# A change to a kernel

A Trainium2 kernel in Tile. Each change is traced through the code before it is run; then its result is given, and at the end why.

## The inputs

From the reference program:

~~~python
kernel_name = 'mk_seq_preln_d1_jaxref_r4_9ed6d1'
_drawn_inputs = setup_inputs
def setup_inputs(seed: int=0):
    np.random.seed(seed)
    _w = jnp.asarray
    def _L0_attn_setup():
        import jax, jax.numpy as jnp
        import numpy as np
        DIM = 256
        HEADS = 16
        DIM_HEAD = 64
        DIM_INNER = HEADS * DIM_HEAD
        def rms_norm(x, gamma):
            eps = 1e-12
            norm = jnp.maximum(jnp.linalg.norm(x, axis=-1, keepdims=True), eps)
            return x / norm * x.shape[-1] ** 0.5 * (gamma + 1.0)
        key = jax.random.key(seed)
        k1, k2, k3 = jax.random.split(key, 3)
        x = jax.random.normal(k1, (2, 512, DIM), dtype=jnp.float32)
        gamma = jnp.zeros((DIM,), dtype=jnp.float32)
        w_qkv = jax.random.normal(k2, (DIM, DIM_INNER * 3), dtype=jnp.float32) * DIM ** (-0.5)
        w_out = jax.random.normal(k3, (DIM_INNER, DIM), dtype=jnp.float32) * DIM_INNER ** (-0.5)
        return {'x': x, 'gamma': gamma, 'w_qkv': w_qkv, 'w_out': w_out}
    _L0_attn_in = _L0_attn_setup()
    def _L0_ffn_setup():
        import jax, jax.numpy as jnp
        import numpy as np
        NUM_EXPERTS = 8
        TOP_K = 2
        key = jax.random.key(seed)
        ks = jax.random.split(key, 4)
        B, S, H, F = (4, 1024, 256, 1024)
        x = jax.random.normal(ks[0], (B, S, H), dtype=jnp.float32)
        router_w = jax.random.normal(ks[1], (H, NUM_EXPERTS), dtype=jnp.float32) * 0.02
        w1 = jax.random.normal(ks[2], (H, F), dtype=jnp.float32) * 0.02
        b1 = jnp.zeros((F,), dtype=jnp.float32)
        w2 = jax.random.normal(ks[3], (F, H), dtype=jnp.float32) * 0.02
        b2 = jnp.zeros((H,), dtype=jnp.float32)
        return {'x': x, 'router_w': router_w, 'w1': w1, 'b1': b1, 'w2': w2, 'b2': b2}
    _L0_ffn_in = _L0_ffn_setup()
    _d = {'L0_attn_x': _L0_attn_in['x'], 'L0_attn_gamma': _L0_attn_in['gamma'], 'L0_attn_w_qkv': _L0_attn_in['w_qkv'], 'L0_attn_w_out': _L0_attn_in['w_out'], 'L0_ffn_router_w': _L0_ffn_in['router_w'], 'L0_ffn_w1': _L0_ffn_in['w1'], 'L0_ffn_b1': _L0_ffn_in['b1'], 'L0_ffn_w2': _L0_ffn_in['w2'], 'L0_ffn_b2': _L0_ffn_in['b2']}
    _x0 = _d['L0_attn_x']
    _d['L0_attn_x'] = jax.random.normal(jax.random.fold_in(jax.random.key(seed), 1), (8, 512, 256), dtype=_x0.dtype)
    del _x0
    return _d
def setup_inputs(seed=0):
    import zlib
    import numpy as np
    out = dict(_drawn_inputs(seed))
    spreads = {'L0_attn_gamma': (0.0, 0.416), 'L0_ffn_b1': (0.0, 0.1), 'L0_ffn_b2': (0.0, 0.1)}
    factors = {'L0_ffn_router_w': 8.0}
    for name, (base, spread) in spreads.items():
        noise = np.random.default_rng([zlib.crc32(name.encode()), seed]).standard_normal(out[name].shape)
        drawn = base * np.exp(spread * noise) if base else spread * noise
        out[name] = jnp.asarray(drawn.astype(out[name].dtype))
    for name, factor in factors.items():
        out[name] = (out[name] * factor).astype(out[name].dtype)
    return out
~~~

## The kernel

This version passes the check below.

~~~python
from contextlib import ExitStack
from math import log
import concourse.bass as bass
import concourse.tile as tile
from concourse import mybir
from concourse.bass import ts
from concourse.masks import make_identity
from concourse._compat import with_exitstack
F32 = mybir.dt.float32
F32R = mybir.dt.float32r
F16 = mybir.dt.float16
U32 = mybir.dt.uint32
AF = mybir.ActivationFunctionType
ALU = mybir.AluOpType
AX = mybir.AxisListType
PSUM = bass.MemoryType.PSUM
DRAM = bass.MemoryType.DRAM
HEADS = 16
DH = 64
LN_EPS = 1e-5
NORM_EPS = 1e-12
P = 128
KEEP = False
PIN = 127
FREE = 3
V1 = 4
WARM = 40
FIRST, LAST_FIRST, SECOND = (9.5, 10.5, 11.5, 12), (12.5, 13.5, 14, 14.5), (2, 3.5, 4, 5.5)
V_LOW, V_HIGH = (-2.5, -1.5, -1, 0), (1.5, 6, 7, 8)
YT = 8
SUMS, SC, NX, RT = (7, 7.5, 8, 8.5), 9, 10, 11.5
L1 = 5
S1 = 0
LX, LW, LV, LB, F2 = 6, 4, 1, 21, 5
RING = 4
SHIFT = 10
VW = 130
class Ordered:
    def __init__(self, tc, engine, on=False):
        self.tc, self.engine, self.on, self.last = tc, engine, on, None
    def __getattr__(self, name):
        method = getattr(self.engine, name)
        def issue(*args, **kw):
            i = method(*args, **kw)
            if self.on:
                if self.last is not None:
                    self.tc.add_manual_dep(
                        i.ins, self.last.name,
                        mybir.DependencyInfo(
                            mybir.DependencyClass.NoSync, mybir.DependencyReason.DATA
                        ),
                        reason="order",
                    )
                self.last = i.ins
            return i
        return issue
class Core:
    def __init__(self, tc):
        nc = tc.nc
        self.tensor = Ordered(tc, nc.tensor, True)
        self.vector, self.scalar = Ordered(tc, nc.vector), Ordered(tc, nc.scalar)
        self.gpsimd, self.sync = Ordered(tc, nc.gpsimd), Ordered(tc, nc.sync)
    def keep_order(self, on):
        for e in (self.vector, self.scalar, self.gpsimd, self.sync):
            e.on = on
@with_exitstack
def preln_block(
    ctx: ExitStack,
    tc: tile.TileContext,
    x: bass.AP,
    gamma: bass.AP,
    w_qkv: bass.AP,
    w_out: bass.AP,
    router_w: bass.AP,
    w1: bass.AP,
    b1: bass.AP,
    w2: bass.AP,
    b2: bass.AP,
    out: bass.AP,
):
    nc = Core(tc)
    nc.keep_order(True)
    B, S, D = x.shape
    INNER = HEADS * DH
    NE = router_w.shape[1]
    NF = w1.shape[1] // P
    NT = S // P
    NC = D // P
    NP = HEADS // 2
    NTA = B * NT
    const = ctx.enter_context(tc.tile_pool(name="const", bufs=1))
    stat = ctx.enter_context(tc.tile_pool(name="stat", bufs=1))
    tiny = ctx.enter_context(tc.tile_pool(name="tiny", bufs=3))
    stage = ctx.enter_context(tc.tile_pool(name="stage", bufs=6))
    dram = ctx.enter_context(tc.tile_pool(name="dram", bufs=1, space=DRAM))
    xr = x.rearrange("b (t p) d -> b p t d", p=P)
    outr = out.rearrange("b (t p) d -> b p t d", p=P)
    xs = {}
    def load_x(b, queues=(nc.sync,)):
        xs[b] = const.tile([P, NT, D], F32, tag="x", name=f"x{b}", bufs=2)
        for i, q in enumerate(queues):
            rows = ts(i, NT // len(queues))
            q.dma_start(out=xs[b][:, rows, :], in_=xr[b][:, rows, :])
    def staged(name, src, eng, shape=(NC, 512)):
        t = stage.tile([P, *shape], F32, tag="stage", name=name)
        eng.dma_start(out=t, in_=src)
        return t
    wqkv_r = w_qkv.rearrange("(c p) f -> p c f", p=P)
    load_x(0, (nc.sync, nc.scalar))
    gam = const.tile([P, NC], F32, name="gam")
    nc.sync.dma_start(out=gam, in_=gamma.rearrange("(c p) -> p c", p=P))
    raw = {}
    for name, off, eng in (
        ("q0", 0, nc.scalar), ("k0", INNER, nc.sync), ("v0", 2 * INNER, nc.sync),
        ("v1", 2 * INNER + 512, nc.sync), ("q1", 512, nc.sync), ("k1", INNER + 512, nc.sync),
    ):
        raw[name] = staged(f"w_{name}", wqkv_r[:, :, off : off + 512], eng)
    load_x(1)
    w_r = const.tile([P, NC, NE], F32, name="w_r")
    b_1 = const.tile([P, NF], F32, name="b_1")
    b_2 = const.tile([P, D], F32, name="b_2")
    def load_small():
        nc.sync.dma_start(out=w_r, in_=router_w.rearrange("(c p) e -> p c e", p=P))
        nc.sync.dma_start(out=b_1, in_=b1.rearrange("(c p) -> p c", p=P))
        nc.sync.dma_start(out=b_2, in_=b2.partition_broadcast(P))
    ident = const.tile([P, P], F32, name="ident")
    make_identity(tc.nc, ident)
    halves = const.tile([P, 2, NT], F32, name="halves")
    nc.vector.memset(halves[:, 0, :], -0.5)
    nc.vector.memset(halves[:, 1, :], 0.5)
    ones = const.tile([P, P], F32R, name="ones")
    nc.vector.memset(ones.bitcast(F32), 1.0)
    gam1 = const.tile([P, NC], F32, name="gam1")
    first = const.tile([P, 1], F32, name="first")
    cold = const.tile([P, 256], F16, name="cold")
    nc.gpsimd.memset(cold, 0.0)
    nc.scalar.activation(first, ones[:, 0:1].bitcast(F32), AF.Exp)
    wqk = [const.tile([P, NC, HEADS, P], F32R, tag=f"big{i}", name=f"wqk{i}") for i in range(2)]
    wr = const.tile([P, NC, 2 * NE], F32R, name="wr")
    def split(hi, lo, src, eng):
        nc.scalar.copy(hi, src)
        return lambda: eng.tensor_tensor(lo, src, hi.bitcast(F32), ALU.subtract)
    def part_qk(n, half, c):
        hs, cs = slice(half * 8, half * 8 + 8), ts("qk".index(n), DH)
        src = raw[f"{n}{half}"].rearrange("p c (h e) -> p c h e", e=DH)[:, c]
        return wqk[0][:, c, hs, cs], wqk[1][:, c, hs, cs], src
    x2d = [dram.tile([P, NT, D], F32, tag=f"x2_{b}", name=f"x2_{b}") for b in range(B)]
    yTd = [dram.tile([P, NC, 2, S], F32, tag=f"yT_{b}", name=f"yT_{b}") for b in range(B)]
    comb = stat.tile([P, B, NT], F32, name="comb")
    with ExitStack() as att:
        work = att.enter_context(tc.tile_pool(name="work", bufs=1))
        e_p = att.enter_context(tc.tile_pool(name="e", bufs=4))
        hl_p = att.enter_context(tc.tile_pool(name="hl", bufs=2))
        o_p = att.enter_context(tc.tile_pool(name="o", bufs=2))
        ps_a = att.enter_context(tc.tile_pool(name="ps_a", bufs=2, space=PSUM))
        ps_s = att.enter_context(tc.tile_pool(name="ps_s", bufs=2, space=PSUM))
        ps_o = att.enter_context(tc.tile_pool(name="ps_o", bufs=1, space=PSUM))
        ps_m = att.enter_context(tc.tile_pool(name="ps_m", bufs=3, space=PSUM))
        def ring(name):
            return [work.tile([P, S], F32R, tag=f"{name}{r}", name=f"{name}{r}") for r in range(RING)]
        KK, QQ, K1, QL = ring("KK"), ring("QQ"), ring("K1"), ring("QL")
        VT = [work.tile([P, HEADS, VW], F16, tag=f"VT{r}", name=f"VT{r}") for r in range(2 * NT)]
        wv = [work.tile([P, NC, INNER], F32R, tag=f"wv{i}", name=f"wv{i}") for i in range(2)]
        wo = [work.tile([P, NP, D], F32R, tag=f"wo{i}", name=f"wo{i}") for i in range(2)]
        MX = [work.tile([P, 32], F32, tag=f"MX{r}", name=f"MX{r}") for r in range(3)]
        xnT, O, OT, po, hl = {}, {}, {}, {}, {}
        def bank(name):
            return ps_m.tile([P, S], F32, tag="pm", name=name)
        scales, wsq = {}, {}
        def square_wv(c, j):
            if j not in wsq:
                wsq[j] = stage.tile([P, NC, 512], F32R, tag="stage", name=f"wsq{j}")
            nc.scalar.activation(
                wsq[j][:, c, :], raw[f"v{j}"][:, c, :], AF.Square, scale=gam1[:, c : c + 1]
            )
        def sum_wv(j):
            pn = bank(f"pn{j}")
            for i in range(4):
                for c in range(NC):
                    nc.tensor.matmul(
                        pn[:, 2 * i : 2 * i + 2], wsq[j][:, c, ts(i, P)], ones[:, 0:2],
                        start=(c == 0 and i == 0), stop=(c == NC - 1), skip_group_check=True,
                    )
            return None, lambda: find_scales(j, pn[:, 0:8].rearrange("p (i two) -> p i two", two=2))
        def find_scales(j, pn):
            v = nc.vector
            n2 = stat.tile([P, 4], F32, name=f"n2_{j}")
            v.tensor_scalar(n2, pn[:, :, 0], 1e-30, 1e36, ALU.max, ALU.min)
            u = stat.tile([P, 4], U32, name=f"u_{j}")
            v.tensor_scalar(u, n2.bitcast(U32), 23, None, ALU.logical_shift_right)
            v.tensor_scalar(u, u, 3, None, ALU.add)
            v.tensor_scalar(u, u, 1, None, ALU.logical_shift_right)
            s = stat.tile([P, 4], U32, name=f"s_{j}")
            v.tensor_scalar(s, u, -1, 202, ALU.mult, ALU.add)
            si = stat.tile([P, 4], U32, name=f"si_{j}")
            v.tensor_scalar(si, u, 52, None, ALU.add)
            v.tensor_scalar(s, s, 23, None, ALU.logical_shift_left)
            v.tensor_scalar(si, si, 23, None, ALU.logical_shift_left)
            scales[j] = s.bitcast(F32), si.bitcast(F32)
        diag = {}
        def place_scales(j):
            diag[j] = stage.tile([P, 4, P], F32R, tag="stage", name=f"dg{j}")
            for i in range(4):
                nc.scalar.activation(
                    diag[j][:, i, :], ident, AF.Copy, scale=scales[j][0][:, i : i + 1]
                )
        def spread_scales(j):
            ps = bank(f"ps{j}")
            for i in range(4):
                nc.tensor.matmul(ps[:, ts(i, P)], ones, diag[j][:, i, :], start=True, stop=True)
            return None, lambda: [scale_wv(c, j, ps) for c in range(NC)]
        def scale_wv(c, j, ps):
            rv = raw[f"v{j}"][:, c, :]
            nc.vector.tensor_tensor(rv, rv, ps, ALU.mult)
        def split_wv(c, j, eng):
            cols = ts(j, 512)
            return split(wv[0][:, c, cols], wv[1][:, c, cols], raw[f"v{j}"][:, c, :], eng)
        raw_o = {}
        def load_wo(j):
            wo_r = w_out.rearrange("(c p) d -> p c d", p=P)
            raw_o[j] = staged(f"w_o{j}", wo_r[:, ts(j, 4), :], nc.sync, (4, D))
        def split_wo(k):
            t = raw_o[k // 4][:, k % 4, :]
            nc.vector.tensor_scalar(t, t, scales[k // 4][1][:, k % 4 : k % 4 + 1], None, ALU.mult)
            return split(wo[0][:, k, :], wo[1][:, k, :], t, nc.vector)
        def split_wr():
            hi, lo = wr[:, :, 0:NE], wr[:, :, NE : 2 * NE]
            return split(hi, lo, w_r, nc.vector)
        norm1, norm2 = {}, {}
        def new_norm(norm, b, tag):
            norm[b] = [tiny.tile([P, NT], F32, tag=f"{n}{tag}", name=n) for n in ("nm", "ssq")]
        def square(nm, ssq, xt, t):
            sq = e_p.tile([P, D], F32, tag="e", name="sq")
            c = slice(t, t + 1)
            nc.scalar.activation(sq, xt[:, t, :], AF.Square, bias=nm[:, c], accum_out=ssq[:, c])
        def sums1(b, ts_):
            if b not in norm1:
                new_norm(norm1, b, 1)
            nm = norm1[b][0][:, ts_]
            nc.vector.tensor_reduce(nm, xs[b][:, ts_, :], AX.X, ALU.add)
            nc.vector.tensor_scalar_mul(nm, nm, -1.0 / D)
        def scale1(b):
            ssq = norm1[b][1]
            t = tiny.tile([P, 2, NT], F32, tag="pow1", name="pow1")
            nc.vector.tensor_scalar(t[:, 0, :], ssq, 1.0 / D, LN_EPS, ALU.mult, ALU.add)
            nc.vector.tensor_scalar_max(t[:, 1, :], ssq, 1e-30)
            nc.gpsimd.tensor_tensor(t, t, halves, ALU.pow)
            norm1[b] += [t[:, 1, :], t[:, 0, :]]
        def scale1_length(b):
            norm, rstd = norm1[b][2:]
            nc.vector.tensor_mul(norm, norm, rstd)
        def scale1_floor(b):
            nc.vector.tensor_scalar_max(norm1[b][2], norm1[b][2], NORM_EPS)
        def scale1_invert(b):
            nc.vector.reciprocal(norm1[b][2], norm1[b][2])
        def scale1_product(b):
            norm, rstd = norm1[b][2:]
            nc.vector.scalar_tensor_tensor(norm, rstd, float(D) ** 0.5, norm, ALU.mult, ALU.mult)
        SCALE1 = (scale1, scale1_length, scale1_floor, scale1_invert, scale1_product)
        xn = {}
        def normalize(norm, b, t, tag):
            if t == 0:
                xn[tag, b] = work.tile([P, NT, D], F32, tag="xn", name=f"{tag}{b}")
            nm, _, sc = norm[b][:3]
            c = slice(t, t + 1)
            nc.vector.tensor_scalar(
                xn[tag, b][:, t, :], xs[b][:, t, :], nm[:, c], sc[:, c], ALU.add, ALU.mult
            )
        def transpose_x(b, c):
            if c == 0:
                xnT[b] = work.tile([P, NC, 2, S], F32R, tag="xnT", name=f"xnT{b}")
            pt = bank("pt")
            for t in range(NT):
                nc.tensor.transpose(pt[:, ts(t, P)], xn["x", b][:, t, ts(c, P)], ident)
            g = gam1[:, c : c + 1]
            hi, lo = xnT[b][:, c, 0, :], xnT[b][:, c, 1, :]
            return (
                lambda: nc.scalar.activation(hi, pt, AF.Copy, scale=g),
                lambda: nc.vector.scalar_tensor_tensor(
                    lo, pt, g, hi.bitcast(F32), ALU.mult, ALU.subtract
                ),
            )
        PARTS = ((0, 0), (1, 0), (0, 1))
        def make_v(b, t, j):
            pm = bank("pv")
            k = 0
            for c in range(NC):
                for i, m in PARTS:
                    nc.tensor.matmul(
                        pm, xnT[b][:, c, i, ts(t, P)], wv[m][:, c, ts(j, 512)],
                        start=(k == 0), stop=(k == 3 * NC - 1),
                    )
                    k += 1
            vt = VT[(b % 2) * NT + t][:, 8 * j : 8 * j + 8, :]
            src = pm.rearrange("p (h e) -> p h e", e=DH)
            return (
                lambda: nc.scalar.copy(vt[:, :, 0:DH], src),
                lambda: nc.vector.tensor_tensor(
                    vt[:, :, DH + 2 : VW], src, vt[:, :, 0:DH], ALU.subtract
                ),
            )
        def qkv(g):
            b, h = divmod(g, HEADS)
            pm = bank("pqk")
            k = 0
            for c in range(NC):
                for i, m in PARTS:
                    nc.tensor.matmul(
                        pm, wqk[m][:, c, h, :], xnT[b][:, c, i, :],
                        start=(k == 0), stop=(k == 3 * NC - 1),
                    )
                    k += 1
            r = g % RING
            kk, qq, k1, ql = KK[r], QQ[r], K1[r], QL[r]
            def copy(dst, src):
                nc.sync.dma_start(out=dst.bitcast(F32), in_=src.bitcast(F32))
            def high():
                nc.scalar.copy(kk, pm)
                copy(qq[0:DH, :], kk[0:DH, :])
                copy(qq[DH:P, :], kk[0:DH, :])
                copy(k1[0:DH, :], kk[DH:P, :])
            def low():
                nc.vector.tensor_tensor(ql, pm, kk.bitcast(F32), ALU.subtract)
                copy(kk[0:DH, :], ql[DH:P, :])
            return high, low
        def find_max(g, t):
            r = g % RING
            pa = ps_a.tile([P, S], F32, tag="pa", name="pa")
            if g < 2:
                q, k = QQ[r][0:DH], K1[r][0:DH, :]
            else:
                q, k = QQ[r], KK[r]
            nc.tensor.matmul(pa, q[:, ts(t, P)], k, start=True, stop=True)
            mx = MX[g % len(MX)]
            return lambda: nc.vector.tensor_reduce(
                mx[:, t : t + 1], pa, AX.X, ALU.max, negate=True
            )
        def place_max(g):
            mt = tiny.tile([32, P], F32, tag="mt", name=f"mt{g}")
            for i in range(4):
                nc.vector.transpose(mt[:, ts(i, 32)], MX[g % len(MX)][ts(i, 32), :])
            nc.vector.tensor_scalar_add(mt[0:NT, :], mt[0:NT, :], SHIFT * log(2.0) * DH**0.5)
            dst = QL[g % RING][DH : DH + 1, :].bitcast(F32)
            nc.sync.dma_start(out=dst.rearrange("o (t q) -> o t q", t=NT), in_=mt[0:NT, :])
        def scores(g, c):
            r = g % RING
            ps = ps_s.tile([P, S], F32, tag="ps", name="ps")
            nc.tensor.matmul(ps, KK[r][:, ts(c, P)], QQ[r], start=True, stop=False)
            nc.tensor.matmul(
                ps, K1[r][0 : DH + 1, ts(c, P)], QL[r][0 : DH + 1, :], start=False, stop=True
            )
            if c == 0:
                hl[g] = [
                    hl_p.tile([P, NT, S], F16, tag=f"e{i}", name=f"e{i}_{g}") for i in range(2)
                ]
            hi, lo = hl[g][0][:, c, :], hl[g][1][:, c, :]
            e = e_p.tile([P, S], F32, tag="e", name="e")
            def exp():
                nc.scalar.activation(e, ps, AF.Exp, scale=DH**-0.5)
                nc.scalar.activation(hi, ps, AF.Exp, scale=DH**-0.5)
            return exp, lambda eng: eng.tensor_tensor(lo, e, hi, ALU.subtract)
        def weigh(g, c):
            b, h = divmod(g, HEADS)
            if c == 0:
                po[g] = ps_o.tile([P, NT, P], F32, tag="po", name=f"po{g}")
            hi, lo = hl[g]
            v = VT[(b % 2) * NT + c][:, h, :]
            for t in range(NT):
                last = c == NT - 1 and t == NT - 1
                for a, w, n in ((hi, v[:, 0 : DH + 1], DH + 1), (hi, v[:, DH + 2 : VW], DH),
                                (lo, v[:, 0 : DH + 1], DH + 1)):
                    nc.tensor.matmul(
                        po[g][:, t, 0:n], a[:, c, ts(t, P)], w,
                        start=(c == 0 and t == 0 and a is hi and n == DH + 1),
                        stop=(last and a is lo), skip_group_check=True,
                    )
        def divide(g):
            h = g % HEADS
            hl.pop(g)
            rden = tiny.tile([P, NT, 1], F32, tag="rden", name="rden")
            nc.vector.reciprocal(rden, po[g][:, :, DH : DH + 1])
            if h % 2 == 0:
                O[g // 2] = o_p.tile([P, NT, P], F32, tag="O", name=f"O{g // 2}")
            nc.vector.tensor_tensor(
                O[g // 2][:, :, ts(h % 2, DH)], po.pop(g)[:, :, 0:DH],
                rden.to_broadcast([P, NT, DH]), ALU.mult,
            )
        def transpose_o(p):
            pt = bank("pot")
            for t in range(NT):
                nc.tensor.transpose(pt[:, ts(t, P)], O[p][:, t, :], ident)
            O.pop(p)
            OT[p] = stage.tile([P, 2, S], F32R, tag="stage", name=f"OT{p}")
            hi, lo = OT[p][:, 0, :], OT[p][:, 1, :]
            return (
                lambda: nc.scalar.copy(hi, pt),
                lambda: nc.vector.tensor_tensor(lo, pt, hi.bitcast(F32), ALU.subtract),
            )
        def project(b, half, t):
            pm = bank("pp")
            k = 0
            for p in range(half * NP // 2, (half + 1) * NP // 2):
                o = OT[b * NP + p]
                for i, m in PARTS:
                    nc.tensor.matmul(
                        pm[:, :D], o[:, i, ts(t, P)], wo[m][:, p, :],
                        start=(k == 0), stop=(k == 3 * NP // 2 - 1),
                    )
                    k += 1
            xt = xs[b][:, t, :]
            if half == 0:
                return None, lambda: nc.vector.tensor_tensor(xt, pm[:, :D], xt, ALU.add)
            if t == 0:
                new_norm(norm2, b, 2)
            nm = norm2[b][0][:, t : t + 1]
            def add():
                nc.vector.scalar_tensor_tensor(
                    xt, pm[:, :D], 1.0, xt, ALU.mult, ALU.add, accum_out=nm
                )
                nc.sync.dma_start(out=x2d[b][:, t, :], in_=xt)
                nc.vector.tensor_scalar_mul(nm, nm, -1.0 / D)
            return None, add
        def square1(b, t):
            square(*norm1[b][:2], xs[b], t)
        def square2(b, t):
            square(*norm2[b][:2], xs[b], t)
        def scale2(b):
            t = tiny.tile([P, NT], F32, tag="pow2", name="pow2")
            nc.vector.tensor_scalar(t, norm2[b][1], 1.0 / D, LN_EPS, ALU.mult, ALU.add)
            nc.gpsimd.tensor_tensor(t, t, halves[:, 0, :], ALU.pow)
            norm2[b].append(t)
        yTs, lgT = {}, {}
        def transpose_y(b, c):
            py = bank("py")
            for t in range(NT):
                nc.tensor.transpose(py[:, ts(t, P)], xn["y", b][:, t, ts(c, P)], ident)
            yT = stage.tile([P, 2, S], F32R, tag="stage", name=f"yT{b}_{c}")
            yTs[b, c] = yT
            hi, lo = yT[:, 0, :], yT[:, 1, :]
            def high():
                nc.scalar.copy(hi, py)
                nc.sync.dma_start(out=yTd[b][:, c, 0], in_=hi.bitcast(F32))
            def low():
                nc.vector.tensor_tensor(lo, py, hi.bitcast(F32), ALU.subtract)
                nc.sync.dma_start(out=yTd[b][:, c, 1], in_=lo.bitcast(F32))
            return high, low
        def router_logits(b):
            pl = bank("pl")
            for c in range(NC):
                yT = yTs.pop((b, c))
                nc.tensor.matmul(
                    pl[0 : 2 * NE, :], wr[:, c, :], yT[:, 0, :],
                    start=(c == 0), stop=False, skip_group_check=True,
                )
                nc.tensor.matmul(
                    pl[0:NE, :], wr[:, c, 0:NE], yT[:, 1, :],
                    start=False, stop=(c == NC - 1), skip_group_check=True,
                )
            lgT[b] = e_p.tile([2 * NE, S], F32, tag="e", name="lgT")
            return lambda: nc.scalar.copy(lgT[b], pl[0 : 2 * NE, :]), None
        def transpose_logits(b):
            pr = bank("pr")
            for t in range(NT):
                nc.tensor.transpose(
                    pr[:, ts(t, 2 * NE)], lgT[b][:, ts(t, P)], ident[0 : 2 * NE, 0 : 2 * NE]
                )
            lg = tiny.tile([P, NT, 2 * NE], F32, tag="lg", name="lg")
            lgs[b] = lg
            return None, lambda: nc.vector.tensor_copy(lg, pr[:, 0 : NT * 2 * NE])
        lgs = {}
        def route(b):
            prob = tiny.tile([P, NT, NE], F32, tag="prob", name="prob")
            one = tiny.tile([P, NT, 1], F32, tag="one", name="one")
            best = tiny.tile([P, NT, 8], F32, tag="best", name="best")
            tops, v = best[:, :, 0:2], nc.vector
            ones8 = one.to_broadcast([P, NT, NE])
            def best_of(t):
                v.max(best[:, t, :], prob[:, t, :])
            return [
                lambda: v.tensor_tensor(
                    prob, lgs[b][:, :, 0:NE], lgs[b][:, :, NE : 2 * NE], ALU.add
                ),
                lambda: v.tensor_reduce(one, prob, AX.X, ALU.max),
                lambda: v.tensor_tensor(prob, prob, ones8, ALU.subtract),
                lambda: nc.scalar.activation(prob, prob, AF.Exp),
                lambda: v.tensor_reduce(one, prob, AX.X, ALU.add),
                lambda: v.reciprocal(one, one),
                lambda: v.tensor_tensor(prob, prob, ones8, ALU.mult),
                lambda: [best_of(t) for t in range(NT)],
                lambda: v.tensor_reduce(one, tops, AX.X, ALU.add),
                lambda: v.reciprocal(one, one),
                lambda: v.tensor_tensor(tops, tops, one.to_broadcast([P, NT, 2]), ALU.mult),
                lambda: v.tensor_reduce(comb[:, b, :], tops, AX.X, ALU.add),
            ]
        def both(fn, *args):
            for part in fn(*args):
                if part is not None:
                    part()
        warm = bank("warm")
        for i in range(WARM):
            nc.tensor.matmul(warm[:, 0:256], cold[:, 0:P], cold, start=True, stop=True)
        for r in range(len(MX)):
            nc.gpsimd.memset(MX[r], 0.0)
        for r in range(RING):
            nc.gpsimd.memset(K1[r][DH : DH + 1, :].bitcast(F32), 1.0)
        for r in range(2 * NT):
            nc.gpsimd.memset(VT[r][:, :, DH : DH + 2], 1.0)
        for t in range(NT):
            sums1(0, slice(t, t + 1))
            square(*norm1[0], xs[0], t)
        nc.vector.tensor_scalar_add(gam1, gam, 1.0)
        scale1(0)
        lows = [split(*part_qk("q", 0, c), nc.vector) for c in range(NC)]
        lows += [split(*part_qk("k", 0, c), nc.gpsimd) for c in range(NC)]
        for low in lows:
            low()
        for fn in SCALE1[1:]:
            fn(0)
        for t in range(NT):
            normalize(norm1, 0, t, "x")
        for c in range(NC):
            square_wv(c, 0)
        parts = [transpose_x(0, c) for c in range(NC)]
        for high, _ in parts:
            high()
        for _, low in parts:
            low()
        _, scales0 = sum_wv(0)
        high0, low0 = qkv(0)
        scales0()
        for t in range(NT):
            sums1(1, slice(t, t + 1))
        high1, low1 = qkv(1)
        high0()
        place_scales(0)
        low0()
        _, scale0 = spread_scales(0)
        high1()
        for t in range(NT):
            square1(1, t)
        high2, low2 = qkv(2)
        low1()
        scale0()
        lows = [split_wv(c, 0, (nc.vector, nc.gpsimd)[c]) for c in range(NC)]
        for low in lows:
            low()
        maxes = [find_max(0, t) for t in range(2)]
        v0 = make_v(0, 0, 0)
        high2()
        maxes[0]()
        maxes[1]()
        maxes = [find_max(0, t) for t in range(2, NT)]
        v1 = make_v(0, 1, 0)
        v0[0]()
        maxes[0]()
        maxes[1]()
        place_max(0)
        low2()
        v0[1]()
        max0 = find_max(1, 0)
        v2 = make_v(0, 2, 0)
        v1[0]()
        max0()
        v1[1]()
        max1 = find_max(1, 1)
        v3 = make_v(0, 3, 0)
        v2[0]()
        max1()
        v2[1]()
        max3 = find_max(1, 2)
        for c in range(NC):
            square_wv(c, 1)
        units = {}
        def at(slot, pos, fn, *args):
            units.setdefault((slot, pos), []).append((fn, args))
        bits = ([], [])
        def bit(row, slot, fn, *args):
            bits[row].append((slot, fn, args))
        held = []
        def take(s, n=1):
            last = held[:]
            held.clear()
            for row in bits:
                for _ in range(n):
                    if row and row[0][0] <= s:
                        _, fn, args = row.pop(0)
                        rest = fn(*args)
                        if rest:
                            held.append(rest)
            for rest in last:
                rest()
        routes = {}
        def route_step(b, k):
            if k == 0:
                routes[b] = route(b)
            routes[b][k]()
        NH = B * HEADS
        for b in range(B):
            s0 = b * HEADS
            for p in range(NP - (b == B - 1)):
                at(s0 + 2 * p + 3, "a", transpose_o, b * NP + p)
            for t, slot in enumerate(FIRST if b < B - 1 else LAST_FIRST):
                at(s0 + slot // 1, "ab"[slot % 1 > 0], project, b, 0, t)
            for t in range(NT):
                if b > 0:
                    slot = V_LOW[t]
                    at(s0 + slot // 1, "ab"[slot % 1 > 0], make_v, b, t, 0)
                slot = V_HIGH[t] if b else V1 + t + 0.5
                at(s0 + slot // 1, "ab"[slot % 1 > 0], make_v, b, t, 1)
            if b + 1 < B:
                for t, slot in enumerate(SECOND):
                    at(s0 + 16 + slot // 1, "ab"[slot % 1 > 0], project, b, 1, t)
                    bit(1, s0 + 16 + slot + 0.5, square2, b, t)
                n = s0 + 16.5 + SECOND[-1]
                bit(1, n, scale2, b)
                for t in range(NT):
                    bit(1, n, normalize, norm2, b, t, "y")
                if b + 2 < B:
                    bit(1, s0 + LB, load_x, b + 2)
                for c in range(NC):
                    at(s0 + 16 + YT + c, "ba"[c], transpose_y, b, c)
                at(s0 + 16 + YT + 1, "b", router_logits, b)
                at(s0 + 16 + YT + 3, "a", transpose_logits, b)
                for k in range(12):
                    bit(1, s0 + 16 + RT, route_step, b, k)
                for t in range(NT if b else 0):
                    bit(0, s0 + SUMS[t], sums1, b + 1, slice(t, t + 1))
                    bit(0, s0 + SUMS[t], square1, b + 1, t)
                for fn in SCALE1:
                    bit(0, s0 + (SC if b else L1), fn, b + 1)
                for t in range(NT):
                    bit(0, s0 + (NX if b else L1), normalize, norm1, b + 1, t, "x")
                for c in range(NC):
                    at(s0 + 12, "ab"[c], transpose_x, b + 1, c)
        def run(slot, pos):
            later = []
            for fn, args in units.pop((slot, pos), []):
                parts = fn(*args)
                if parts:
                    later.append(parts)
            return later
        def finish(later):
            for parts in later:
                for part in parts:
                    if part is not None:
                        part()
        yT, x2, hs, res, ffn_w, ffn_raw = {}, {}, {}, {}, {}, {}
        def load_w(n, j):
            if n not in ffn_w:
                shape = [P, 2, NC, NF * P] if n == 1 else [P, 2, NF, D]
                ffn_w[n] = const.tile(shape, F32R, tag=f"big{n - 1}", name=f"w{n}s")
            if n == 1:
                if j == 0:
                    ffn_raw[n] = work.tile([P, 2, NC, 512], F32, tag="xnT", name="w_1")
                t = ffn_raw[n][:, j]
                src = w1.rearrange("(c p) f -> p c f", p=P)[:, :, ts(j, 512)]
            else:
                pool, tag = ((const, "x"), (work, "xn"))[j]
                bufs = {"bufs": 2} if j == 0 else {}
                t = pool.tile([P, NT, D], F32, tag=tag, name=f"w_2{j}", **bufs)
                src = w2.rearrange("(c p) d -> p c d", p=P)[:, ts(j, 4), :]
            nc.sync.dma_start(out=t, in_=src)
            ffn_raw[n, j] = t
        def split_w(n, j, i, eng):
            w, t = ffn_w[n], ffn_raw[n, j]
            if n == 1:
                return split(w[:, 0, i, ts(j, 512)], w[:, 1, i, ts(j, 512)], t[:, i, :], eng)
            else:
                r, q = slice(4 * j + 2 * i, 4 * j + 2 * i + 2), slice(2 * i, 2 * i + 2)
                return split(w[:, 0, r, :], w[:, 1, r, :], t[:, q, :], eng)
        def both_w(*args):
            split_w(*args)()
        def load_y(b):
            yT[b] = []
            if b % 2:
                both_c = work.tile([P, NC, 2, S], F32R, tag="xnT", name=f"y_{b}")
            for c in range(NC):
                if b % 2:
                    t = both_c[:, c]
                else:
                    t = stage.tile([P, 2, S], F32R, tag="stage", name=f"y_{b}_{c}")
                nc.sync.dma_start(out=t.bitcast(F32), in_=yTd[b][:, c])
                yT[b].append(t)
        def load_x2(b):
            x2[b] = hl_p.tile([P, NT, D], F32, tag="e0", name=f"x2s_{b}")
            nc.sync.dma_start(out=x2[b], in_=x2d[b])
        def expand(b, f):
            if f < NT:
                t = work.tile([P, 2, S], F32R, tag=f"VT{b % 2 * NT + f}", name=f"h{b}_{f}")
                hs[b, f] = t[:, 0, :], t[:, 1, :]
            else:
                hs[b, f] = tuple(
                    work.tile([P, S], F32R, tag=f"{n}{f - NT}", name=f"{n}{b}_{f}")
                    for n in (("KK", "QQ"), ("K1", "QL"))[b % 2]
                )
            if f % 2 == 0:
                ph = ps_s.tile([P, S], F32, tag="ps", name="ph")
            else:
                ph = ps_a.tile([P, S], F32, tag="pa", name="ph")
            k = 0
            for c in range(NC):
                for i, m in PARTS:
                    nc.tensor.matmul(
                        ph, ffn_w[1][:, m, c, ts(f, P)], yT[b][c][:, i, :],
                        start=(k == 0), stop=(k == 3 * NC - 1),
                    )
                    k += 1
            h = e_p.tile([P, S], F32, tag="e", name="h")
            hi, lo = hs[b, f]
            def gelu():
                for dst in (h, hi):
                    nc.scalar.activation(dst, ph, AF.Gelu_apprx_tanh, bias=b_1[:, f : f + 1])
            return gelu, lambda: nc.vector.tensor_tensor(lo, h, hi.bitcast(F32), ALU.subtract)
        def contract(b, t):
            if t == 0:
                res[b] = hl_p.tile([P, NT, D], F32, tag="e1", name=f"res{b}")
            pf = bank("pf")
            k = 0
            for f in range(NF):
                for i, m in PARTS:
                    nc.tensor.matmul(
                        pf[:, :D], hs[b, f][i][:, ts(t, P)], ffn_w[2][:, m, f, :],
                        start=(k == 0), stop=(k == 3 * NF - 1),
                    )
                    k += 1
            r = res[b][:, t, :]
            nc.vector.tensor_tensor(r, pf[:, :D], b_2, ALU.add)
            nc.vector.scalar_tensor_tensor(
                r, r, comb[:, b, t : t + 1], x2[b][:, t, :], ALU.mult, ALU.add
            )
            nc.sync.dma_start(out=outr[b][:, t, :], in_=r)
        for j in range(2):
            at(NH - 4, "d", load_w, 1, j)
            at(NH - 4, "d", load_w, 2, j)
        for n in (1, 2):
            for j in range(2):
                for i in range(2):
                    if n == 1:
                        bit(1, NH - 2 + j * 0.5, split_w, n, j, i, nc.vector)
        at(NH - 1, "d", load_y, 0)
        for c in range(NC):
            bit(0, 0, split, *part_qk("q", 1, c), nc.vector)
            bit(0, 0, split, *part_qk("k", 1, c), nc.gpsimd)
        bit(0, 4, split_wr)
        at(S1, "b", sum_wv, 1)
        bit(1, S1 + 1.1, place_scales, 1)
        at(S1 + 1, "b", spread_scales, 1)
        for c in range(NC):
            bit(1, S1 + 2.1, split_wv, c, 1, (nc.vector, nc.gpsimd)[c])
        for j in range(2):
            at(LW + LV * j, "d", load_wo, j)
        at(3, "d", load_small)
        for k in range(NP):
            bit(0, F2, split_wo, k)
        for row in bits:
            row.sort(key=lambda item: item[0])
        before = [v3]
        for s in range(NH + 1):
            if s == FREE:
                nc.keep_order(KEEP)
            if s == PIN:
                nc.keep_order(True)
            live = 0 <= s < NH
            ahead = 0 <= s + 2 < NH
            if live:
                exp0, low0 = scores(s, 0)
                exp1, low1 = scores(s, 1)
            if max3:
                max3()
            finish(before)
            if live:
                exp0()
            if s + 1 < NH:
                max0 = find_max(s + 1, 3)
            more = 1 < s + 3 < NH
            if more:
                high_qk, low_qk = qkv(s + 3)
            if s + 1 < NH:
                max0()
                place_max(s + 1)
            take(s + 0.0)
            if live:
                exp1()
            if live:
                low0(nc.gpsimd)
                low1(nc.vector if s == NH - 1 else nc.gpsimd)
                exp2, low2 = scores(s, 2)
            if ahead:
                max1 = find_max(s + 2, 0)
            take(s + 0.2)
            later = run(s, "a")
            if more:
                high_qk()
            if ahead:
                max1()
            if more:
                low_qk()
            if live:
                exp2()
                low2(nc.gpsimd)
                exp3, low3 = scores(s, 3)
            finish(later)
            if ahead:
                max2 = find_max(s + 2, 1)
            if 0 <= s - 1 < NH:
                for c in range(NT):
                    weigh(s - 1, c)
            if live:
                exp3()
                low3(nc.vector if s == NH - 1 else nc.gpsimd)
            if ahead:
                max2()
            take(s + 0.5)
            take(s + 0.5)
            run(s, "d")
            before = run(s, "b")
            if 0 <= s - 1 < NH:
                divide(s - 1)
            max3 = find_max(s + 2, 2) if ahead else None
            take(s + 0.7)
        finish(before)
        take(NH + 9, 99)
        take(NH + 9)
        b = B - 1
        tail = []
        for t in range(NT):
            tail += [(both_w, 2, t // 2, t % 2, nc.vector), (both, project, b, 1, t)]
        tail += [(square2, b, t) for t in range(NT)] + [(scale2, b), None, None]
        tail += [(normalize, norm2, b, t, "y") for t in range(NT)] + [None, None]
        for c in range(NC):
            tail += [(both, transpose_y, b, c), None]
        tail += [(both, router_logits, b), None, None, (both, transpose_logits, b), None]
        tail += [(route_step, b, k) for k in range(12)]
        nc.scalar.activation(first, ones[:, 0:1].bitcast(F32), AF.Gelu_apprx_tanh)
        first_rows = expand(0, 0)
        both(transpose_o, NH // 2 - 1)
        finish([first_rows])
        def step(fn, *args):
            fn(*args)
            if tail:
                item = tail.pop(0)
                if item is not None:
                    item[0](*item[1:])
        for bb in range(B + 1):
            for k in range(NT):
                for f in (2 * k, 2 * k + 1) if bb < B else ():
                    if bb or f:
                        step(both, expand, bb, f)
                if bb > 0:
                    step(contract, bb - 1, k)
                if bb < B and k == 0:
                    load_x2(bb)
                if bb + 1 < B and k == 1:
                    load_y(bb + 1)
        assert not units and not bits[0] and not bits[1]
_INS = [
    "L0_attn_x", "L0_attn_gamma", "L0_attn_w_qkv", "L0_attn_w_out", "L0_ffn_router_w",
    "L0_ffn_w1", "L0_ffn_b1", "L0_ffn_w2", "L0_ffn_b2",
]
_OUTS = [((8, 512, 256), "float32")]
def kernel(**inputs):
    import numpy as _np
    import concourse.bacc as _bacc
    import concourse.tile as _tile
    from concourse import mybir as _mybir
    from concourse.bass_utils import run_bass_kernel_spmd as _run
    nc = _bacc.Bacc("TRN2", target_bir_lowering=False, num_devices=1)
    arrays, args = {}, []
    for name in _INS:
        a = _np.ascontiguousarray(inputs[name])
        arrays[f"in_{name}_dram"] = a
        args.append(
            nc.dram_tensor(
                f"in_{name}_dram", a.shape, _mybir.dt.from_np(a.dtype), kind="ExternalInput"
            ).ap()
        )
    for i, (shape, dtype) in enumerate(_OUTS):
        dt = _mybir.dt.from_np(_np.dtype(dtype))
        args.append(nc.dram_tensor(f"out_{i}_dram", shape, dt, kind="ExternalOutput").ap())
    with _tile.TileContext(nc, schedule_with_timeline_sim=True) as tc:
        preln_block(tc, *args)
    r = _run(nc, [arrays], core_ids=[0])
    got = tuple(r.results[0][f"out_{i}_dram"] for i in range(len(_OUTS)))
    return got[0]
~~~

## The check

Each version is built for the chip and then run in the instruction-level simulator with its race detector on. The run must end, and the outputs must be finite and agree with the reference within bounds. A version can fail by a data race, a semaphore race, a deadlock, NaN or inf, wrong values, a read of memory that it has not written, or a refusal by the build. The simulator fills memory that was never written with NaN and refuses most reads of bytes that still belong to an earlier tile. Tile gives a tile its slot at its first write; tiles of one tag take their slots in the order in which the code first writes them, while other ready work may be reordered; a deadlock over slots is found when the kernel is built.

## Change 1, to the kernel above

~~~diff
--- before.py
+++ after.py
@@ -25,6 +25,7 @@
 FREE = 3
 V1 = 4
 WARM = 40
+BV, BA = True, True
 FIRST, LAST_FIRST, SECOND = (9.5, 10.5, 11.5, 12), (12.5, 13.5, 14, 14.5), (2, 3.5, 4, 5.5)
 V_LOW, V_HIGH = (-2.5, -1.5, -1, 0), (1.5, 6, 7, 8)
 YT = 8
@@ -38,11 +39,12 @@
 class Ordered:
     def __init__(self, tc, engine, on=False):
         self.tc, self.engine, self.on, self.last = tc, engine, on, None
+        self.behind = False
     def __getattr__(self, name):
         method = getattr(self.engine, name)
         def issue(*args, **kw):
             i = method(*args, **kw)
-            if self.on:
+            if self.on or self.behind:
                 if self.last is not None:
                     self.tc.add_manual_dep(
                         i.ins, self.last.name,
@@ -51,7 +53,7 @@
                         ),
                         reason="order",
                     )
-                self.last = i.ins
+            self.last = i.ins
             return i
         return issue
 class Core:
@@ -584,7 +586,9 @@
                 for _ in range(n):
                     if row and row[0][0] <= s:
                         _, fn, args = row.pop(0)
+                        nc.vector.behind, nc.scalar.behind = BV, BA
                         rest = fn(*args)
+                        nc.vector.behind = nc.scalar.behind = False
                         if rest:
                             held.append(rest)
             for rest in last:
@@ -616,7 +620,7 @@
                 for t in range(NT):
                     bit(1, n, normalize, norm2, b, t, "y")
                 if b + 2 < B:
-                    bit(1, s0 + LB, load_x, b + 2)
+                    at(s0 + LB, "d", load_x, b + 2)
                 for c in range(NC):
                     at(s0 + 16 + YT + c, "ba"[c], transpose_y, b, c)
                 at(s0 + 16 + YT + 1, "b", router_logits, b)
~~~

### Trace

1. The hunks, in order:
- `BV, BA = True, True` are new constants.
- `Ordered` gains `behind`. An edge to `self.last` is now added when `self.on or self.behind`, and `self.last` is updated on every issue. This touches order on all engines, with no buffer.
- `take` sets `behind` on vector and scalar around `fn(*args)`, but not around the `held` rests.
- `load_x(b + 2)` moves from row 1 of `bits` at s0+21 to `at(s0+21, "d")`. It touches tag `x` (2 buffers) and `xs[b+2]`.

2. `last` now follows unpinned instructions. Could `keep_order(True)` at s=127 or an early `behind` meet None or a later instruction? Every edge points from a newly traced instruction to one already traced on the same engine. Edges alone therefore form no cycle. A cycle needs a slot wait, where an earlier-traced first write waits for a later-traced reader.

3. Is the moved load still run? For b=0..5 its slots are 21, 37, ..., 101. `run(s, "d")` pops each one, so `assert not units` is satisfied. The sync proxy is never `behind`, and `KEEP` is False for s=3..126, so this DMA does not hold up other sync DMAs. The first reader, `sums1(b+2)`, is due at slot s0+23, after the name `xs[b+2]` exists.

4. Which slot does x2 take? Tag `x` has `bufs=2`, held by x0 and x1. x1 is still needed for `project(1, ...)`, slots 25.5 and later. x2 therefore waits until x0's last accessor is done. Accessors of x0 traced after slot 21 "d" are the add of `project(0,1,3)` (slot 21 "b", finished at 22), `square2(0,3)`, and `normalize(norm2, 0, t, "y")` for t=0..3. The release depends on all of them, so the x2 DMA waits for later-traced vector work. Without extra vector order that is harmless.

5. Row 1 by hand for b=0. `square2` is due at 18.5, 20, 20.5 and 22. Then n = 16.5+5.5 = 22 gives `scale2` and four `normalize`. Early entries (1.1, 2.1) are long gone, and route steps start at 27.5. A slot has five takes: +0.0, +0.2, +0.5, +0.5, +0.7. At s=22:
- 22.0: `square2(0,3)`
- 22.2: `scale2(0)`
- 22.5: normalize t=0
- 22.5: normalize t=1
- 22.7: normalize t=2

Six entries meet five takes, so normalize t=3 is left for take(23.0).

6. Row 0 by hand. With b=1, `bit(0, s0 + SUMS[t], sums1, b + 1, ...)` gives 16+7 = 23 for `sums1(2, slice(0,1))`. Earlier entries (due 0, 4, 5) are about 18 in number and drain at five per slot well before 23. The entry is popped at take(23.0).

7. Order inside take(23.0): `for row in bits` visits row 0 first. `sums1(2, 0)` issues `tensor_reduce(nm, xs[2][:, 0:1, :])` and then `tensor_scalar_mul(nm, nm, ...)`, and `last` on vector becomes that multiply. Row 1 follows with normalize(norm2, 0, 3, "y"), a `tensor_scalar` reading `xs[0][:, 3, :]` while `behind` is `BV` = True. It gets an edge to the multiply. Could something traced between them take over `last`? Nothing is: `sums1` returns None and `held` runs only after the loop.

8. Closing the chain:
- normalize(0, t=3) must follow the multiply on vector.
- The multiply reads `nm` from the reduce.
- The reduce reads x2, written by the `load_x(2)` DMA.
- That DMA needs x0's slot, whose release needs normalize(0, t=3).

Does NoSync weaken this? It still fixes order in the vector queue, and the Trainium skill's PSUM page describes the VectorE queue as strict FIFO. An instruction queued behind one that waits cannot start. The cycle holds on every schedule.

9. Did the unchanged version have it? `on` was False at s=23, so normalize(0, 3) carried no edge to the reduce and could be scheduled ahead. The load's old place, take(21.0), also preceded these readers. The new vector edge is what closes the loop.

10. Remaining places. Scalar edges: `square1(2,0)` comes in a later take, after `square2(0,3)` at 22.0, so scalar adds no loop there. The same vector pattern recurs for b=1..5 at s0+23. No operand, shape, bank or space changes.

11. Ranking: one certain fault, a slot cycle through tag `x` at s=23, met while the schedule is built, before any value exists. The forecast is a deadlock.

Verdict before the run: it deadlocks (chance of passing: 4 in 100).

### Result

The version deadlocked.

~~~text
DeadlockException: Deadlock detected!
Tile x2_3295 (needed by I-3296, InstDMACopy from kernel.py::46) is waiting for a slot of tag 'x' of pool 'const' (bufs=2); all of that tag's slots are held by x0_69, x1_86.
Tile ps_3594 (needed by I-3595, InstMatmult from kernel.py::46) is waiting for a slot of tag 'ps' (without tag= or offset=, a tile's tag is its name) of pool 'ps_s' (bufs=2); all of that tag's slots are held by ps_3490, ps_3521.
If the tiles on a line above must be live at the same time, raise bufs= for their tag or give some of them another tag.
  line 884, in kernel: with _tile.TileContext(nc, schedule_with_timeline_sim=True) as tc:
~~~

## Trying a fix

Step 8 found this fault: x2_3295 is the `load_x(2)` tile, and x0_69 is the holder that step 8's normalize must free. The ps_3594 line likely follows from the stall. The repair here traces `sums1(b + 1, ...)` after that last normalize, in every batch.

~~~diff
--- before.py
+++ after.py
@@ -30,5 +30,5 @@
 V_LOW, V_HIGH = (-2.5, -1.5, -1, 0), (1.5, 6, 7, 8)
 YT = 8
-SUMS, SC, NX, RT = (7, 7.5, 8, 8.5), 9, 10, 11.5
+SUMS, SC, NX, RT = (7.1, 7.5, 8, 8.5), 9, 10, 11.5
 L1 = 5
 S1 = 0
~~~

`take(23.0)` now pops only the last normalize; `sums1(2, ...)` follows at 23.2. Its three followers land at 23.5, 23.5 and 23.7, so entries due from 24 and `scale1` at 25 keep their takes. The six loads up to 101 share this pattern. Stage holds at most six tiles as counted. The remaining risk is a second slot cycle through the new edges, hidden by this first stop. Chance of passing: 85 in 100.

The patched version passed the check.

The pass confirms that tracing the first `sums1` one take later breaks the cycle with `BV, BA` and the moved load intact, though not on a chip, where the patched version was not run. It cures the fault and adds no order beyond what the change asked for. It gives up only the old takes of the first `sums1` and the three entries behind it. One constant serves all six batches, and the code shows no other place to mend.

## Why change 1 failed

The rule comes from the code: while `behind` is true, `add_manual_dep` ties each vector or scalar instruction to the one last traced on its engine, so a reader of a new tile must not be traced before a use of the tile whose slot it needs when a chain of these edges puts that use behind the reader. Before the change the same two calls stood in the same order, protected by `on` being False there, with no `behind` edge.

On a chip. The build stops while the instructions are being ordered, so no program exists and nothing reaches a chip.

The trace in hindsight. The forecast was right, by the true cause. Steps 7 and 8 decided it.

Step 1 is false in saying that the update of `last` touches order on all engines: the tensor proxy is built with `on` True and already updated `last` on every issue, so nothing changes there. This does not touch the verdict.

Step 6 is false in "about 18 in number": the row 0 entries due at 0, 4 and 5 are 4 + 1 + 17 = 22. They still drain before 23.

Step 4's list of later accessors of x0 omits the store `nc.sync.dma_start(out=x2d[b][:, t, :], in_=xt)` issued by the add of `project(0, 1, 3)`; it changes nothing.

Recounted and correct: six row 1 entries against five takes in slot 22, and loads at slots 21 to 101. The result settles that a NoSync edge enters the slot deadlock. The failing version stopped at x2, so the recurrence for b = 1 to 5 was not seen by itself; the patched version passed with all six batches shifted.

To carry over. When a change adds order edges in trace order on one engine, look for a reader of a new tile in a shared tag that is traced before a use of the tile whose slot it needs, and check whether the edges put that use behind the reader, counting the queue entries per take.
